# A change to a kernel

A Trainium2 kernel in raw Bass. Each change is traced through the code before it is run; then its result is given, and at the end why.

## The inputs

The reference program's inputs, by name, type and shape:

~~~text
x: float32 [32, 128, 128]
cond_256: float32 [32, 32]
L0_cond_Wq: float32 [128, 128]
L0_cond_Wk: float32 [128, 128]
L0_cond_Wv: float32 [128, 128]
L0_cond_Wo: float32 [128, 128]
L0_cond_g1w: float32 [128, 32]
L0_cond_g1b: float32 [128]
L0_cond_b1w: float32 [128, 32]
L0_cond_b1b: float32 [128]
L0_cond_g2w: float32 [128, 32]
L0_cond_g2b: float32 [128]
L0_cond_b2w: float32 [128, 32]
L0_cond_b2b: float32 [128]
L0_cond_gate_w: float32 [512, 128]
L0_cond_hid_w: float32 [512, 128]
L0_cond_out_w: float32 [128, 512]
~~~

## The kernel

This version passes the check below.

~~~python
from contextlib import ExitStack
import concourse.bass as bass
from concourse import mybir
ALU = mybir.AluOpType
ACT = mybir.ActivationFunctionType
AX = mybir.AxisListType
F32 = mybir.dt.float32
F32R = mybir.dt.float32r
BF16 = mybir.dt.bfloat16
EPS = 1e-6
def bass_cond_transformer_block(
    nc: bass.Bass,
    x: bass.AP,
    cond: bass.AP,
    mod_w: bass.AP,
    mod_b: bass.AP,
    attn_w: bass.AP,
    ffn_in_w: bass.AP,
    ffn_out_w: bass.AP,
    out: bass.AP,
):
    L, B, D = x.shape
    DT = cond.shape[0]
    H = 16
    DH = D // H
    HC = ffn_out_w.shape[1]
    NB = 4
    G = B // NB
    W = NB * L
    HALVES = 2
    HH = H // HALVES
    HQ = 4
    BEATS = 2 * NB
    BW = HALVES * HQ * L
    WIN = 2
    PB = NB // WIN
    PW = PB * L
    PIECES = WIN * HC
    VW = 32
    VROW = HH * VW + DH
    DEN = HALVES * DH
    PARTS = 3
    Q_PART = [0, 0, 0, 1, 1, 2]
    K_PART = [0, 1, 2, 0, 1, 0]
    NBUF = 3
    VBUF = 2
    PBUF = 3
    MB = NB // 2
    MROWS = H * MB
    HALF_ROWS = 64
    RAW_ROWS = 62
    SHIFT = RAW_ROWS
    STK = 16 * 2 * len(Q_PART)
    SCALE = float(DH) ** -0.5
    assert D == 128 and L == 128 and W == 512 and B % (2 * NB) == 0 and H * DH == D and HC == 4
    MEAN, INV1, SCALE1, XT1, HI1 = -30, -28, -26, -23, -15
    VALUE, KEY, QUERY = -7, -14, -13
    STACK = -12
    RAW, MAXT = -7, -3
    PV = 1
    OT, TR2, NORM, TRO, WO, X1, INV2, XT2, HI2, RESID = 2, 2, 2, 3, 3, 4, 5, 6, 7, 6
    FFN, OUT, FINAL, WSTEP = 10, 15, 17, HC + 1
    LAST = BEATS * (G - 1) + FINAL + WSTEP
    SPREAD = BEATS * G + RAW + 1 - FFN
    ctx = ExitStack()
    with ctx:
        def sb(name, shape, dt=F32):
            return ctx.enter_context(nc.sbuf_tensor(name, shape, dt))
        def bank(name, width=512):
            return ctx.enter_context(nc.psum_tensor(name, [128, width], F32))
        def sem(name):
            return ctx.enter_context(nc.semaphore(name))
        cond_s = sb("cond_s", [DT, B])
        mod_w_s = sb("mod_w_s", [DT, 4, D])
        mod_b_s = sb("mod_b_s", [D, 4])
        attn_w_s = sb("attn_w_s", [D, 4, D])
        ffn_in_s = sb("ffn_in_s", [D, 2, HC * 128])
        ffn_out_s = sb("ffn_out_s", [128, HC, D])
        qk_hi = sb("qk_hi", [D, 2, D], F32R)
        qk_lo = sb("qk_lo", [D, 2, D], F32R)
        ffn_hi = sb("ffn_hi", [D, 2, HC * 128], F32R)
        ffn_lo = sb("ffn_lo", [D, 2, HC * 128], F32R)
        mod = sb("mod", [D, 4, B])
        ident = sb("ident", [128, 128])
        mhalf = sb("mhalf", [128, NB])
        zero = sb("zero", [128, 1])
        ones = sb("ones", [H * NB, L], BF16)
        x_s = sb("x_s", [L, B * D])
        sqx = sb("sqx", [L, NB, D])
        sq1 = sb("sq1", [L, NB])
        ms1 = sb("ms1", [L, NB])
        inv1 = sb("inv1", [L, NB])
        xs1 = sb("xs1", [L, 2, NB, D])
        xn1 = sb("xn1", [D, 3, NB, L])
        xn1_hi = sb("xn1_hi", [D, W], F32R)
        xn1_lo = sb("xn1_lo", [D, W], F32R)
        qp = sb("qp", [D, 2, PARTS, W], BF16)
        kp = sb("kp", [D, 2, PARTS, W], BF16)
        q_rest = sb("q_rest", [D, W])
        k_rest = sb("k_rest", [D, W])
        qs = [sb(f"qs{u}", [128, HH, W], BF16) for u in range(NBUF)]
        ks = [sb(f"ks{u}", [128, HH, W], BF16) for u in range(NBUF)]
        va = [sb(f"va{u}", [L, NB, HALVES * VROW]) for u in range(VBUF)]
        nmax = [sb(f"nmax{u}", [L, 2 * 128]) for u in range(2)]
        shift = sb("shift", [MROWS, 2, 2, L], BF16)
        p_s = sb("p_s", [L, PBUF, BW])
        ot_s = sb("ot_s", [128, 2, 2 * L])
        rden = sb("rden", [L, H])
        o_s = sb("o_s", [L, D])
        oT_s = sb("oT_s", [D, L])
        x1 = sb("x1", [L, NB, D])
        sqx1 = sb("sqx1", [L, NB, D])
        ms2 = sb("ms2", [L, NB])
        inv2 = sb("inv2", [L, NB])
        xs2 = sb("xs2", [L, NB, D])
        xn2 = sb("xn2", [D, NB, L])
        xn2_hi = sb("xn2_hi", [D, NB, L], F32R)
        xn2_lo = sb("xn2_lo", [D, NB, L], F32R)
        th = sb("th", [128, 2, PW])
        gated = sb("gated", [128, PW])
        hT = sb("hT", [128, PIECES, PW])
        resid = sb("resid", [L, 2, NB, D])
        score = bank("score", BW)
        raw = bank("raw", BW)
        pv = bank("pv")
        tok = bank("tok")
        ffn = bank("ffn")
        proj = bank("proj")
        s_x = [sem("s_xin0"), sem("s_xin1")]
        s_xrest = sem("s_xrest")
        s_modw, s_modb, s_attnw = sem("s_modw"), sem("s_modb"), sem("s_attnw")
        s_ffnin, s_ffnout = sem("s_ffnin"), sem("s_ffnout")
        s_stack = [sem(f"s_stack{u}") for u in range(NBUF)]
        s_shiftrow = [[sem(f"s_shiftrow{u}{b}") for b in range(NB)] for u in range(NBUF)]
        s_out = sem("s_out")
        s_ident0, s_ident, s_mhalf, s_nmax0, s_ones, s_table = (sem("s_ident0"), sem("s_ident"), sem("s_mhalf"),
                                                                sem("s_nmax0"), sem("s_ones"), sem("s_table"))
        s_zero = sem("s_zero")
        s_va0 = [sem(f"s_va0{u}") for u in range(VBUF)]
        s_onerows = [sem(f"s_onerows{u}") for u in range(NBUF)]
        s_zeroq, s_zerok = [sem(f"s_zeroq{u}") for u in range(NBUF)], [sem(f"s_zerok{u}") for u in range(NBUF)]
        s_modp, s_mod, s_whi, s_wlo = sem("s_modp"), sem("s_mod"), sem("s_whi"), sem("s_wlo")
        s_sq1 = sem("s_sq1")
        s_ms1, s_inv1, s_xs1, s_xt1, s_xn1, s_hi1, s_lo1 = (sem("s_ms1"), sem("s_inv1"), sem("s_xs1"), sem("s_xt1"),
                                                            sem("s_xn1"), sem("s_hi1"), sem("s_lo1"))
        s_v, s_va = sem("s_v"), sem("s_va")
        s_q, s_qhi, s_qrest, s_qmid, s_qlo = sem("s_q"), sem("s_qhi"), sem("s_qrest"), sem("s_qmid"), sem("s_qlo")
        s_k, s_khi, s_krest, s_kmid, s_klo = sem("s_k"), sem("s_khi"), sem("s_krest"), sem("s_kmid"), sem("s_klo")
        s_raw, s_max, s_maxT, s_shi, s_slo = sem("s_raw"), sem("s_max"), sem("s_maxT"), sem("s_shi"), sem("s_slo")
        s_score, s_exp, s_pv, s_ot, s_tr2, s_rden = (sem("s_score"), sem("s_exp"), sem("s_pv"), sem("s_ot"),
                                                     sem("s_tr2"), sem("s_rden"))
        s_o, s_oTp, s_oT, s_wo, s_x1 = sem("s_o"), sem("s_oTp"), sem("s_oT"), sem("s_wo"), sem("s_x1")
        s_ms2, s_inv2, s_xs2, s_xt2, s_xn2, s_hi2, s_lo2 = (sem("s_ms2"), sem("s_inv2"), sem("s_xs2"), sem("s_xt2"),
                                                            sem("s_xn2"), sem("s_hi2"), sem("s_lo2"))
        s_up, s_tanh, s_gated, s_h, s_y, s_resid, s_fin = (sem("s_up"), sem("s_tanh"), sem("s_gated"), sem("s_h"),
                                                           sem("s_y"), sem("s_resid"), sem("s_fin"))
        def buf(g):
            return g % NBUF
        def stacked(g):
            return STK * (g // NBUF + 1)
        def shifted(g):
            return 32 * (g // NBUF + 1)
        def vbuf(g):
            return g % VBUF
        def tile_rows(e, n):
            return slice(HALF_ROWS * e, HALF_ROWS * e + n)
        def batch_cols(t):
            return slice((t // 2) * L, (t // 2) * L + L)
        def pair_cols(e, j):
            return slice((e * HQ + j) * L, (e * HQ + j + 1) * L)
        def due(T, first, n=1, every=1, since=0, floor=None):
            out = []
            for g in range(since, G):
                for i in range(n):
                    at = BEATS * g + first + every * i
                    if T == (at if floor is None else max(at, floor)):
                        out.append((g, i))
            return out
        def early(g):
            return g == 2
        def xt1_dst(g, b):
            if g < 2:
                return (score[:, 0:L], score[:, 512:512 + L], raw[:, 0:L], raw[:, 512:512 + L])[b]
            return (tok, ffn)[b % 2][:, 0:L] if early(g) else score[:, (b % 2) * 512:(b % 2) * 512 + L]
        def raw_dst(g, t):
            return score if g == 0 and t % 2 and t < BEATS - 1 else raw
        def key_dst(g):
            return pv if g == 1 else proj
        def query_dst(g):
            return (ffn, tok, proj)[min(g, 2)]
        def ffn_dst(n):
            return ffn[:] if n < SPREAD else (raw[:, 0:512], raw[:, 512:1024], ffn[:])[(n - SPREAD) % 3]
        def out_dst(g, w):
            return score[:, 0:512] if g == G - 1 and w == WIN - 1 else proj[:]
        def scores_in(T):
            return T if 0 <= T < BEATS * G else None
        def window_cols(g, w):
            return bass.ds(g * W + w * PB * D, PB * D)
        block = ctx.enter_context(nc.Block())
        @block.sync
        def _(sp):
            def stack_rows(g, dst, parts, part_of, part, ready):
                sp.wait_ge(ready, g + 1)
                for r in range(len(part_of)):
                    if part_of[r] == part:
                        sp.dma_start(dst[buf(g)][r::DH, :, :].rearrange("p h w -> p (h w)"),
                                     parts[:, g % 2, part, :]).then_inc(s_stack[buf(g)], 16)
            def shift_rows(g, half):
                for b in range(MB):
                    for i, ready in enumerate((s_shi, s_slo)):
                        sp.wait_ge(ready, 2 * g + half + 1)
                        sp.dma_start(qs[buf(g)][SHIFT + i::HALF_ROWS, :, (MB * half + b) * L:(MB * half + b + 1) * L],
                                     shift[H * b:H * (b + 1), half, i, :]).then_inc(
                                         s_shiftrow[buf(g)][MB * half + b], 16)
            def store(g, w):
                sp.wait_ge(s_fin, WIN * g + w + 1)
                sp.dma_start(out.rearrange("l b d -> l (b d)")[:, window_cols(g, w)],
                             x_s[:, window_cols(g, w)]).then_inc(s_out, 16)
            def stack(g):
                if g >= NBUF:
                    sp.wait_ge(s_score, BEATS * (g - NBUF + 1))
                else:
                    sp.wait_ge(s_zeroq[g], 1)
                    sp.wait_ge(s_zerok[g], 1)
                    sp.wait_ge(s_ones, 1)
                    for i in range(2):
                        sp.dma_start(ks[g][SHIFT + i::HALF_ROWS, :, :].rearrange("p h w -> p (h w)"),
                                     ones[:]).then_inc(s_onerows[g], 16)
                stack_rows(g, ks, kp, K_PART, 0, s_khi)
                if g == 0:
                    stack_rows(g, ks, kp, K_PART, 1, s_kmid)
                    stack_rows(g, ks, kp, K_PART, 2, s_klo)
                    stack_rows(g, qs, qp, Q_PART, 1, s_qmid)
                else:
                    stack_rows(g, qs, qp, Q_PART, 0, s_qhi)
                    stack_rows(g, ks, kp, K_PART, 1, s_kmid)
                    stack_rows(g, ks, kp, K_PART, 2, s_klo)
                    stack_rows(g, qs, qp, Q_PART, 1, s_qmid)
                stack_rows(g, qs, qp, Q_PART, 2, s_qlo)
            x_cols = x.rearrange("l b d -> l (b d)")
            sp.dma_start(x_s[:, 0:W], x_cols[:, 0:W]).then_inc(s_x[0], 16)
            sp.dma_start(mod_b_s[:], mod_b).then_inc(s_modb, 16)
            sp.dma_start(x_s[:, W:2 * W], x_cols[:, W:2 * W]).then_inc(s_x[1], 16)
            sp.dma_start(attn_w_s[:], attn_w).then_inc(s_attnw, 16)
            sp.dma_start(ffn_in_s[:], ffn_in_w).then_inc(s_ffnin, 16)
            sp.dma_start(ffn_out_s[:], ffn_out_w).then_inc(s_ffnout, 16)
            sp.dma_start(x_s[:, 2 * W:], x_cols[:, 2 * W:]).then_inc(s_xrest, 16)
            stack(0)
            stack(1)
            shift_rows(0, 0)
            for T in range(LAST + 1):
                for g, w in due(T, FINAL, WIN, WSTEP):
                    store(g, w)
                for g, half in due(T, MAXT, 2, HQ):
                    shift_rows(g, half)
                for g, _ in due(T, STACK, since=2):
                    stack(g)
            sp.wait_ge(s_out, 16 * WIN * G)
        @block.tensor
        def _(pe):
            def split_product(dst, w_hi, w_lo, v_hi, v_lo):
                pe.matmul(dst, w_hi, v_hi, start=True, stop=False)
                pe.matmul(dst, w_hi, v_lo, start=False, stop=False)
                return pe.matmul(dst, w_lo, v_hi, start=False, stop=True)
            def a_transpose(g, b, T=None):
                pe.wait_ge(s_xs1, g + 1)
                if T is not None:
                    if scores_in(T) is not None:
                        pe.wait_ge(s_exp, T + 1)
                elif g == 1:
                    pe.wait_ge(s_xn1, b + 1)
                elif early(g):
                    pe.wait_ge(s_xn1, NB * g + max(b - 1, 0))
                    pe.wait_ge(s_qrest, 2)
                pe.transpose(xt1_dst(g, b), xs1[:, g % 2, b, :], ident[:]).then_inc(s_xt1, 1)
            def a_values(g):
                pe.wait_ge(s_xn1, NB * (g + 1))
                if g == 0:
                    pe.wait_ge(s_attnw, 16)
                    pe.wait_ge(s_krest, 1)
                elif g == 1:
                    pe.wait_ge(s_va, 1)
                else:
                    pe.wait_ge(s_qrest, g + 1)
                if g >= 3:
                    pe.wait_ge(s_fin, WIN * (g - 3) + 1)
                for b in range(NB):
                    mm = pe.matmul(proj[:, b * L:(b + 1) * L], xn1[:, g % 3, b, :], attn_w_s[:, 2, :],
                                   start=True, stop=True)
                mm.then_inc(s_v, 1)
            def a_key(g):
                pe.wait_ge(s_lo1, 2 * (g + 1))
                if g == 0:
                    pe.wait_ge(s_wlo, 1)
                elif g > 1:
                    pe.wait_ge(s_va, g)
                split_product(key_dst(g)[:], qk_hi[:, 1, :], qk_lo[:, 1, :], xn1_hi[:], xn1_lo[:]).then_inc(s_k, 1)
            def a_query(g):
                if g == 1:
                    pe.wait_ge(s_mod, 4)
                elif g > 1:
                    pe.wait_ge(s_krest, g + 1)
                split_product(query_dst(g)[:], qk_hi[:, 0, :], qk_lo[:, 0, :], xn1_hi[:], xn1_lo[:]).then_inc(s_q, 1)
            def b_raw(g, t):
                if t == 0:
                    pe.wait_ge(s_stack[buf(g)], stacked(g))
                if g == 0:
                    if t == 0:
                        pe.wait_ge(s_xn1, 2 * NB)
                    if t == BEATS - 1:
                        pe.wait_ge(s_max, t)
                    elif t >= 2:
                        pe.wait_ge(s_max, t - 1)
                else:
                    pe.wait_ge(s_max, BEATS * g + t)
                for j in range(HQ):
                    for e in range(HALVES):
                        h8 = HQ * (t % 2) + j
                        mm = pe.matmul(raw_dst(g, t)[:, pair_cols(e, j)],
                                       qs[buf(g)][tile_rows(e, RAW_ROWS), h8, batch_cols(t)],
                                       ks[buf(g)][tile_rows(e, RAW_ROWS), h8, batch_cols(t)], start=True, stop=True)
                mm.then_inc(s_raw, 1)
            def b_maxT(g, half):
                pe.wait_ge(s_max, BEATS * g + HQ * (half + 1))
                if g == 0 and half == 0:
                    pe.wait_ge(s_nmax0, 2)
                    pe.wait_ge(s_krest, 2)
                pe.transpose(pv[:, 3 * L:4 * L], nmax[g % 2][:, half * 128:half * 128 + 128],
                             ident[:]).then_inc(s_maxT, 1)
            def c_score(g, t):
                if t % 2 == 0:
                    pe.wait_ge(s_shiftrow[buf(g)][t // 2], shifted(g))
                if t == 0 and g < NBUF:
                    pe.wait_ge(s_onerows[g], 32)
                if g == 0 and t == 0:
                    pe.wait_ge(s_max, BEATS - 2)
                for f, b in due(BEATS * g + t - 1, XT1, NB, 2, since=3):
                    pe.wait_ge(s_xn1, NB * f + b + 1)
                if BEATS * g + t > 0:
                    pe.wait_ge(s_exp, BEATS * g + t)
                for j in range(HQ):
                    for e in range(HALVES):
                        h8 = HQ * (t % 2) + j
                        mm = pe.matmul(score[:, pair_cols(e, j)],
                                       ks[buf(g)][tile_rows(e, HALF_ROWS), h8, batch_cols(t)],
                                       qs[buf(g)][tile_rows(e, HALF_ROWS), h8, batch_cols(t)], start=True, stop=True)
                mm.then_inc(s_score, 1)
            def c_pv(g, t, T):
                if t == 0:
                    pe.wait_ge(s_va, g + 1)
                pe.wait_ge(s_exp, BEATS * g + t + 1)
                for f, i in due(T - 1, XT2, NB, 2):
                    pe.wait_ge(s_xn2, NB * f + i + 1)
                for f, half in due(T - 1, MAXT, 2, HQ):
                    pe.wait_ge(s_slo, 2 * f + half + 1)
                for e in range(HALVES):
                    for j in range(HQ):
                        at = e * HH * VW + (HQ * (t % 2) + j) * VW
                        mm = pe.matmul(pv[VW * j:VW * j + VW, (t % 2) * L:(t % 2 + 1) * L],
                                       va[vbuf(g)][:, t // 2, at:at + VW], p_s[:, (BEATS * g + t) % PBUF, pair_cols(e, j)],
                                       start=(e == 0), stop=(e == HALVES - 1))
                mm.then_inc(s_pv, 1)
            def c_tr2(g, i):
                pe.wait_ge(s_ot, NB * g + i + 1)
                if NB * g + i > 0:
                    pe.wait_ge(s_x1, NB * g + i)
                for r in range(2):
                    mm = pe.transpose(tok[:, r * L:(r + 1) * L], ot_s[:, i % 2, r * L:(r + 1) * L], ident[:])
                mm.then_inc(s_tr2, 1)
            def c_tro(g, i):
                pe.wait_ge(s_o, NB * g + i + 1)
                pe.transpose(tok[:, 2 * L:3 * L], o_s[:], ident[:]).then_inc(s_oTp, 1)
            def c_wo(g, i):
                pe.wait_ge(s_oT, NB * g + i + 1)
                pe.matmul(tok[:, 3 * L:4 * L], oT_s[:], attn_w_s[:, 3, :], start=True, stop=True).then_inc(s_wo, 1)
            def d_xt2(g, i, T):
                pe.wait_ge(s_xs2, NB * g + i + 1)
                if g == G - 1 and i > 0:
                    pe.wait_ge(s_xn2, NB * g + i)
                for f, n in due(T, OT, NB, 2):
                    pe.wait_ge(s_ot, NB * f + n + 1)
                pe.transpose(pv[:, 2 * L:3 * L], xs2[:, i, :], ident[:]).then_inc(s_xt2, 1)
            def d_gate_up(g, p):
                w, ch = divmod(p, HC)
                if g == 0 and p == 0:
                    pe.wait_ge(s_wlo, 2)
                if ch == 0:
                    pe.wait_ge(s_lo2, NB * g + PB * (w + 1))
                n = PIECES * g + p
                if 0 < n < SPREAD:
                    pe.wait_ge(s_h, n)
                elif SPREAD <= n < SPREAD + 2:
                    pe.wait_ge(s_max, BEATS * G)
                elif n >= SPREAD + 2:
                    pe.wait_ge(s_h, n - 2)
                cs = slice(ch * 128, ch * 128 + 128)
                hi, lo = (x[:, PB * w:PB * (w + 1), :].rearrange("d b l -> d (b l)") for x in (xn2_hi, xn2_lo))
                split_product(ffn_dst(n)[:, 0:PW], ffn_hi[:, 0, cs], ffn_lo[:, 0, cs], hi, lo)
                split_product(ffn_dst(n)[:, PW:2 * PW], ffn_hi[:, 1, cs], ffn_lo[:, 1, cs], hi, lo).then_inc(s_up, 1)
            def d_out(g, w, half):
                if g == 0 and w == 0 and half == 0:
                    pe.wait_ge(s_ffnout, 16)
                if half == 0:
                    pe.wait_ge(s_qrest, min(g + 4 + w, G))
                    pe.wait_ge(s_va, min(g + 3 + w, G))
                    if g == G - 1 and w == WIN - 1:
                        pe.wait_ge(s_exp, BEATS * G)
                    elif g + w > 0:
                        pe.wait_ge(s_fin, WIN * g + w)
                pe.wait_ge(s_h, PIECES * g + HC * w + 2 * half + 2)
                for ch in (2 * half, 2 * half + 1):
                    for b in range(PB):
                        mm = pe.matmul(out_dst(g, w)[:, b * D:(b + 1) * D], hT[:, HC * w + ch, b * L:(b + 1) * L],
                                       ffn_out_s[:, ch, :], start=(ch == 0 and b == 0), stop=(ch == HC - 1),
                                       skip_group_check=True)
                mm.then_inc(s_y, 1)
            def unread_products(n):
                for _ in range(n):
                    pe.matmul(proj[:, 0:2 * D], qk_hi[:, 1, :], qk_hi[:].rearrange("d n e -> d (n e)"), start=True, stop=True)
            pe.wait_ge(s_modw, 32)
            for i in range(4):
                mm = pe.matmul(tok[:, i * B:(i + 1) * B], mod_w_s[:, i, :], cond_s[:], start=True, stop=True)
            mm.then_inc(s_modp, 1)
            pe.wait_ge(s_mod, 4)
            pe.wait_ge(s_ident, 1)
            for b in range(NB):
                a_transpose(0, b)
            a_key(0)
            a_query(0)
            for b in range(NB):
                a_transpose(1, b)
            pe.wait_ge(s_krest, 1)
            unread_products(24)
            a_key(1)
            a_query(1)
            b_raw(0, 0)
            b_raw(0, 1)
            unread_products(4)
            b_raw(0, 2)
            unread_products(4)
            b_raw(0, 3)
            unread_products(4)
            b_raw(0, 4)
            b_maxT(0, 0)
            b_raw(0, 5)
            a_transpose(2, 0)
            a_transpose(2, 1)
            a_values(0)
            a_transpose(2, 2)
            b_raw(0, 6)
            a_transpose(2, 3)
            for T in range(LAST + 1):
                for g, t in due(T, 0, BEATS):
                    c_score(g, t)
                for g, t in due(T, RAW, BEATS):
                    b_raw(g, t)
                for g, t in due(T, PV, BEATS):
                    c_pv(g, t, T)
                for g, i in due(T, TRO, NB, 2):
                    c_tro(g, i)
                for g, p in due(T, FFN, PIECES):
                    d_gate_up(g, p)
                for g, half in due(T, MAXT, 2, HQ):
                    b_maxT(g, half)
                for g, b in due(T, XT1, NB, 2, since=3):
                    a_transpose(g, b, T)
                for w in range(WIN):
                    for g, half in due(T, OUT + WSTEP * w, 2):
                        d_out(g, w, half)
                for g, i in due(T, WO, NB, 2):
                    c_wo(g, i)
                for g, i in due(T, XT2, NB, 2):
                    d_xt2(g, i, T)
                for g, i in due(T, TR2, NB, 2):
                    c_tr2(g, i)
                for g, _ in due(T, VALUE, since=1):
                    a_values(g)
                for g, _ in due(T, KEY, since=2):
                    a_key(g)
                for g, _ in due(T, QUERY, since=2):
                    a_query(g)
        @block.scalar
        def _(act):
            def a_mean(g):
                act.wait_ge(s_xrest, 16)
                act.wait_ge(s_inv1, g)
                for b in range(NB):
                    act.activation(sqx[:, b, :], x_s[:, bass.ds(g * W + b * D, D)], ACT.Square, scale=float(D) ** -0.5,
                                   accum_out=sq1[:, b:b + 1]).then_inc(s_sq1, 1)
            def a_norm(g, b):
                act.wait_ge(s_xt1, NB * g + b + 1)
                if b == 0 and g >= 3:
                    act.wait_ge(s_v, g - 2)
                    act.wait_ge(s_lo1, 2 * (g - 2))
                act.activation(xn1[:, g % 3, b, :], xt1_dst(g, b), ACT.Identity,
                               scale=mod[:, 0, bass.ds(g * NB + b, 1)],
                               bias=mod[:, 1, bass.ds(g * NB + b, 1)]).then_inc(s_xn1, 1)
            def a_values(g):
                act.wait_ge(s_v, g + 1)
                if g < VBUF:
                    act.wait_ge(s_va0[g], 3)
                else:
                    act.wait_ge(s_pv, BEATS * (g - VBUF + 1))
                heads = va[vbuf(g)][:].rearrange("l b (e q) -> l (b e) q", e=HALVES)[:, :, 0:HH * VW]
                act.activation(heads.rearrange("l n (h v) -> l n h v", v=VW)[:, :, :, 0:DH],
                               proj[:].rearrange("l (n h d) -> l n h d", h=HH, d=DH), ACT.Copy).then_inc(s_va, 1)
            def a_high(g, ready, src, dst, done):
                act.wait_ge(ready, g + 1)
                if g > 1:
                    act.wait_ge(s_stack[buf(g - 2)], stacked(g - 2))
                act.activation(dst[:, g % 2, 0, :], src[:], ACT.Copy).then_inc(done, 1)
            def a_middle(g, ready, rest, dst, done):
                act.wait_ge(ready, g + 1)
                act.activation(dst[:, g % 2, 1, :], rest[:], ACT.Copy).then_inc(done, 1)
            def c_exp(g, t):
                n = BEATS * g + t
                act.wait_ge(s_score, n + 1)
                if n >= PBUF:
                    act.wait_ge(s_pv, n - PBUF + 1)
                act.activation(p_s[:, n % PBUF, :], score[:], ACT.Exp, scale=SCALE).then_inc(s_exp, 1)
            def c_ot(g, i):
                act.wait_ge(s_pv, BEATS * g + 2 * i + 2)
                if NB * g + i >= 2:
                    act.wait_ge(s_tr2, NB * g + i - 1)
                act.activation(ot_s[:, i % 2, :], pv[:, 0:2 * L], ACT.Copy).then_inc(s_ot, 1)
            def c_oT(g, i):
                act.wait_ge(s_oTp, NB * g + i + 1)
                if NB * g + i > 0:
                    act.wait_ge(s_wo, NB * g + i)
                act.activation(oT_s[:], tok[:, 2 * L:3 * L], ACT.Copy).then_inc(s_oT, 1)
            def d_norm(g, i):
                act.wait_ge(s_xt2, NB * g + i + 1)
                if g > 0:
                    act.wait_ge(s_lo2, NB * (g - 1) + i + 1)
                act.activation(xn2[:, i, :], pv[:, 2 * L:3 * L], ACT.Identity,
                               scale=mod[:, 2, bass.ds(g * NB + i, 1)],
                               bias=mod[:, 3, bass.ds(g * NB + i, 1)]).then_inc(s_xn2, 1)
            def d_tanh(g, p):
                n = PIECES * g + p
                if n == 0:
                    act.wait_ge(s_table, 1)
                act.wait_ge(s_up, n + 1)
                if n >= 2:
                    act.wait_ge(s_gated, n - 1)
                act.activation(th[:, p % 2, :], ffn_dst(n)[:, 0:PW], ACT.Tanh, scale=0.5).then_inc(s_tanh, 1)
            def zero_fill(dst, done):
                act.activation(dst, zero[:].to_broadcast([128, dst.shape[1]]), ACT.Copy).then_inc(done, 1)
            def stack_high_queries():
                act.wait_ge(s_qhi, 1)
                act.wait_ge(s_zeroq[0], 1)
                for r in range(len(Q_PART)):
                    if Q_PART[r] == 0:
                        act.dma_start(qs[0][r::DH, :, :].rearrange("p h w -> p (h w)"),
                                      qp[:, 0, 0, :]).then_inc(s_stack[0], 16)
            act.dma_start(mod_w_s[:], mod_w).then_inc(s_modw, 16)
            act.dma_start(cond_s[:], cond).then_inc(s_modw, 16)
            act.wait_ge(s_mhalf, 1)
            act.activation(th[:, 0, 0:NB], mhalf[:], ACT.Exp).then_inc(s_table, 1)
            act.wait_ge(s_zero, 1)
            zero_fill(qs[1][:].rearrange("d h w -> d (h w)").bitcast(F32), s_zeroq[1])
            act.wait_ge(s_modp, 1)
            act.wait_ge(s_modb, 16)
            for i in range(4):
                act.activation(mod[:, i, :], tok[:, i * B:(i + 1) * B], ACT.Identity,
                               bias=mod_b_s[:, i:i + 1]).then_inc(s_mod, 1)
            act.wait_ge(s_mod, 4)
            for b in range(NB):
                a_norm(0, b)
            a_high(0, s_k, key_dst(0), kp, s_khi)
            a_middle(0, s_krest, k_rest, kp, s_kmid)
            a_high(0, s_q, query_dst(0), qp, s_qhi)
            a_norm(1, 0)
            a_norm(1, 1)
            a_middle(0, s_qrest, q_rest, qp, s_qmid)
            stack_high_queries()
            a_norm(1, 2)
            a_norm(1, 3)
            a_high(1, s_k, key_dst(1), kp, s_khi)
            a_high(1, s_q, query_dst(1), qp, s_qhi)
            a_middle(1, s_krest, k_rest, kp, s_kmid)
            a_middle(1, s_qrest, q_rest, qp, s_qmid)
            a_mean(2)
            a_mean(3)
            zero_fill(va[1][:].rearrange("l b v -> l (b v)"), s_va0[1])
            a_norm(2, 0)
            a_norm(2, 1)
            a_values(0)
            a_norm(2, 2)
            a_norm(2, 3)
            for T in range(LAST + 1):
                for g, _ in due(T, KEY + 1, since=2):
                    a_high(g, s_k, key_dst(g), kp, s_khi)
                for g, _ in due(T, QUERY + 1, since=2):
                    a_high(g, s_q, query_dst(g), qp, s_qhi)
                for g, t in due(T, 0, BEATS):
                    c_exp(g, t)
                for g, i in due(T, OT, NB, 2):
                    c_ot(g, i)
                for g, _ in due(T, KEY + 1, since=2):
                    a_middle(g, s_krest, k_rest, kp, s_kmid)
                for g, i in due(T, TRO, NB, 2):
                    c_oT(g, i)
                for g, p in due(T, FFN, PIECES):
                    d_tanh(g, p)
                for g, _ in due(T, MEAN, since=4):
                    a_mean(g)
                for g, i in due(T, XT2, NB, 2):
                    d_norm(g, i)
                for g, b in due(T, XT1, NB, 2, since=3):
                    a_norm(g, b)
                for g, _ in due(T, QUERY + 1, since=2):
                    a_middle(g, s_qrest, q_rest, qp, s_qmid)
                for g, _ in due(T, VALUE, since=1):
                    a_values(g)
        @block.vector
        def _(dve):
            def a_mean(g):
                dve.wait_ge(s_x[g], 16)
                dve.wait_ge(s_inv1, g)
                for b in range(NB):
                    xb = x_s[:, bass.ds(g * W + b * D, D)]
                    dve.scalar_tensor_tensor(out=sqx[:, b, :], in0=xb, scalar=1.0 / D, in1=xb,
                                             op0=ALU.mult, op1=ALU.mult, accum_out=sq1[:, b:b + 1]).then_inc(s_sq1, 1)
            def a_hi(g, n):
                dve.wait_ge(s_xn1, NB * g + 2 * n + 2)
                if n == 0 and g > 0:
                    dve.wait_ge(s_q, g)
                    dve.wait_ge(s_lo1, 2 * g)
                dve.tensor_copy(xn1_hi[:, 2 * n * L:2 * (n + 1) * L],
                                xn1[:, g % 3, 2 * n:2 * n + 2, :].rearrange("d b l -> d (b l)")).then_inc(s_hi1, 1)
            def a_rest(g, src, parts, rest, high, lowest, done):
                dve.wait_ge(high, g + 1)
                if g > 0:
                    dve.wait_ge(lowest, g)
                dve.tensor_tensor(rest[:], src[:], parts[:, g % 2, 0, :], ALU.subtract).then_inc(done, 1)
            def lowest_first(rest, parts, mid, done):
                dve.wait_ge(mid, 1)
                dve.tensor_tensor(parts[:, 0, 2, :], rest[:], parts[:, 0, 1, :], ALU.subtract).then_inc(done, 1)
            def scale_first(g):
                dve.wait_ge(s_inv1, g + 1)
                dve.tensor_tensor(xs1[:, g], x_s[:, g * W:(g + 1) * W].rearrange("l (b d) -> l b d", b=NB),
                                  inv1[:].unsqueeze(2).to_broadcast([L, NB, D]), ALU.mult).then_inc(s_xs1, 1)
            def lo_first(n):
                dve.wait_ge(s_hi1, n + 1)
                at = slice(2 * n * L, 2 * (n + 1) * L)
                dve.tensor_tensor(xn1_lo[:, at], xn1[:, 0, 2 * n:2 * n + 2, :].rearrange("d b l -> d (b l)"),
                                  xn1_hi[:, at].bitcast(F32), ALU.subtract).then_inc(s_lo1, 1)
            def b_max(g, t):
                dve.wait_ge(s_raw, BEATS * g + t + 1)
                if t == 0:
                    if g == 0:
                        dve.wait_ge(s_nmax0, 2)
                    if g >= 2:
                        dve.wait_ge(s_maxT, 2 * (g - 1))
                at = 128 * (t // HQ) + H * (t // 2 % MB)
                heads = nmax[g % 2][:, at:at + H].rearrange("l (e q j) -> l e q j", e=HALVES, q=2)
                dve.tensor_reduce(heads[:, :, t % 2, :],
                                  raw_dst(g, t)[:].rearrange("l (e j m) -> l e j m", e=HALVES, j=HQ),
                                  AX.X, ALU.max, negate=True).then_inc(s_max, 1)
            def b_shift(g, half):
                dve.wait_ge(s_maxT, 2 * g + half + 1)
                if g > 0:
                    for b in range(MB):
                        dve.wait_ge(s_shiftrow[buf(g - 1)][MB * half + b], shifted(g - 1))
                dve.tensor_copy(shift[:, half, 0, :], pv[0:MROWS, 3 * L:4 * L]).then_inc(s_shi, 1)
                dve.wait_ge(s_shi, 2 * g + half + 1)
                dve.tensor_tensor(shift[:, half, 1, :], pv[0:MROWS, 3 * L:4 * L], shift[:, half, 0, :],
                                  ALU.subtract).then_inc(s_slo, 1)
            def c_norm(g, i):
                n = NB * g + i
                dve.wait_ge(s_tr2, n + 1)
                heads = tok[:, 0:2 * L].rearrange("l (q v) -> l q v", v=VW)
                dve.reciprocal(rden[:].rearrange("l (q e) -> l q e", e=HALVES),
                               heads[:, :, DEN:DEN + HALVES]).then_inc(s_rden, 1)
                dve.wait_ge(s_rden, n + 1)
                if n > 0:
                    dve.wait_ge(s_oTp, n)
                dve.tensor_tensor(o_s[:].rearrange("l (q e d) -> l q e d", e=HALVES, d=DH),
                                  heads[:, :, 0:DEN].rearrange("l q (e d) -> l q e d", e=HALVES),
                                  rden[:].rearrange("l (q e) -> l q e", e=HALVES).unsqueeze(3).to_broadcast(
                                      [L, H // HALVES, HALVES, DH]), ALU.mult).then_inc(s_o, 1)
            def c_x1(g, i):
                n = NB * g + i
                dve.wait_ge(s_wo, n + 1)
                if g > 0:
                    dve.wait_ge(s_xs2, n - NB + 1)
                    if i == 0:
                        dve.wait_ge(s_resid, WIN * g)
                dve.tensor_tensor(x1[:, i, :], tok[:, 3 * L:4 * L], x_s[:, bass.ds(g * W + i * D, D)],
                                  ALU.add).then_inc(s_x1, 1)
                dve.wait_ge(s_x1, n + 1)
                dve.tensor_tensor_reduce(sqx1[:, i, :], x1[:, i, :], x1[:, i, :], 1.0 / D, EPS, ALU.mult, ALU.add,
                                         ms2[:, i:i + 1]).then_inc(s_ms2, 1)
            def d_hi(g, i):
                dve.wait_ge(s_xn2, NB * g + i + 1)
                if g > 0:
                    dve.wait_ge(s_up, PIECES * (g - 1) + HC * (i // PB + 1))
                    dve.wait_ge(s_lo2, NB * (g - 1) + i + 1)
                dve.tensor_copy(xn2_hi[:, i, :], xn2[:, i, :]).then_inc(s_hi2, 1)
            def d_hidden(g, p):
                n = PIECES * g + p
                w, ch = divmod(p, HC)
                dve.wait_ge(s_tanh, n + 1)
                if n > 0:
                    dve.wait_ge(s_h, n)
                dve.scalar_tensor_tensor(out=gated[:], in0=th[:, p % 2, :], scalar=1.0, in1=ffn_dst(n)[:, 0:PW],
                                         op0=ALU.add, op1=ALU.mult).then_inc(s_gated, 1)
                dve.wait_ge(s_gated, n + 1)
                if g > 0:
                    dve.wait_ge(s_y, 2 * WIN * (g - 1) + 2 * w + ch // 2 + 1)
                dve.scalar_tensor_tensor(out=hT[:, p, :], in0=gated[:], scalar=0.5, in1=ffn_dst(n)[:, PW:2 * PW],
                                         op0=ALU.mult, op1=ALU.mult).then_inc(s_h, 1)
            def d_final(g, w):
                dve.wait_ge(s_y, 2 * WIN * g + 2 * w + 2)
                dve.wait_ge(s_resid, WIN * g + w + 1)
                dve.tensor_tensor(x_s[:, window_cols(g, w)], out_dst(g, w)[:, 0:PB * D],
                                  resid[:, g % 2, PB * w:PB * (w + 1), :].rearrange("l b d -> l (b d)"),
                                  ALU.add).then_inc(s_fin, 1)
            def zero_queries(u):
                dve.memset(qs[u][:].bitcast(F32), 0.0).then_inc(s_zeroq[u], 1)
            def zero_values(u):
                dve.memset(va[u][:], 0.0).then_inc(s_va0[u], 1)
            dve.memset(ones[:], 1.0).then_inc(s_ones, 1)
            zero_queries(0)
            a_mean(0)
            scale_first(0)
            a_mean(1)
            dve.wait_ge(s_attnw, 16)
            dve.tensor_copy(qk_hi[:], attn_w_s[:, 0:2, :]).then_inc(s_whi, 1)
            for n in range(2):
                a_hi(0, n)
                lo_first(n)
            scale_first(1)
            a_rest(0, key_dst(0), kp, k_rest, s_khi, s_klo, s_krest)
            a_rest(0, query_dst(0), qp, q_rest, s_qhi, s_qlo, s_qrest)
            a_hi(1, 0)
            lowest_first(q_rest, qp, s_qmid, s_qlo)
            a_hi(1, 1)
            zero_values(0)
            a_rest(1, key_dst(1), kp, k_rest, s_khi, s_klo, s_krest)
            a_rest(1, query_dst(1), qp, q_rest, s_qhi, s_qlo, s_qrest)
            for t in range(HQ):
                b_max(0, t)
            b_shift(0, 0)
            for t in range(HQ, BEATS - 1):
                b_max(0, t)
            for T in range(LAST + 1):
                for g, w in due(T, FINAL, WIN, WSTEP):
                    d_final(g, w)
                for g, i in due(T, X1, NB, 2):
                    c_x1(g, i)
                for g, i in due(T, HI2, NB, 2):
                    d_hi(g, i)
                for g, _ in due(T, QUERY + 1, since=2):
                    a_rest(g, query_dst(g), qp, q_rest, s_qhi, s_qlo, s_qrest)
                for g, _ in due(T, KEY + 1, since=2):
                    a_rest(g, key_dst(g), kp, k_rest, s_khi, s_klo, s_krest)
                for g, t in due(T, RAW, BEATS):
                    b_max(g, t)
                for g, half in due(T, MAXT, 2, HQ):
                    b_shift(g, half)
                if T == HQ:
                    dve.wait_ge(s_ffnin, 16)
                    dve.tensor_copy(ffn_hi[:], ffn_in_s[:]).then_inc(s_whi, 1)
                for g, p in due(T, FFN, PIECES):
                    d_hidden(g, p)
                for g, i in due(T, NORM, NB, 2):
                    c_norm(g, i)
                for g, _ in due(T, HI1, since=2):
                    a_hi(g, 0)
                    a_hi(g, 1)
        @block.gpsimd
        def _(pool):
            def a_inv(g):
                pool.wait_ge(s_sq1, NB * (g + 1))
                pool.tensor_scalar(ms1[:], sq1[:], EPS, None, ALU.add).then_inc(s_ms1, 1)
                pool.wait_ge(s_ms1, g + 1)
                if g > 0:
                    pool.wait_ge(s_xs1, g)
                pool.tensor_tensor(inv1[:], ms1[:], mhalf[:], ALU.pow).then_inc(s_inv1, 1)
            def a_scale(g):
                pool.wait_ge(s_inv1, g + 1)
                if g > 1:
                    pool.wait_ge(s_xt1, NB * (g - 1))
                pool.tensor_tensor(xs1[:, g % 2], x_s[:, bass.ds(g * W, W)].rearrange("l (b d) -> l b d", b=NB),
                                   inv1[:].unsqueeze(2).to_broadcast([L, NB, D]), ALU.mult).then_inc(s_xs1, 1)
            def a_lo(g, n):
                pool.wait_ge(s_hi1, 2 * g + n + 1)
                if n == 0 and g > 0:
                    pool.wait_ge(s_q, g)
                at = slice(2 * n * L, 2 * (n + 1) * L)
                pool.tensor_tensor(xn1_lo[:, at], xn1[:, g % 3, 2 * n:2 * n + 2, :].rearrange("d b l -> d (b l)"),
                                   xn1_hi[:, at].bitcast(F32), ALU.subtract).then_inc(s_lo1, 1)
            def a_lowest(g, rest, parts, mid, done):
                pool.wait_ge(mid, g + 1)
                if g > 1:
                    pool.wait_ge(s_stack[buf(g - 2)], stacked(g - 2))
                pool.tensor_tensor(parts[:, g % 2, 2, :], rest[:], parts[:, g % 2, 1, :],
                                   ALU.subtract).then_inc(done, 1)
            def d_inv(g, i):
                n = NB * g + i
                pool.wait_ge(s_ms2, n + 1)
                if n > 0:
                    pool.wait_ge(s_xs2, n)
                pool.tensor_tensor(inv2[:, i:i + 1], ms2[:, i:i + 1], mhalf[:, 0:1], ALU.pow).then_inc(s_inv2, 1)
            def d_scale(g, i):
                pool.wait_ge(s_inv2, NB * g + i + 1)
                if g > 0:
                    pool.wait_ge(s_xt2, NB * (g - 1) + i + 1)
                pool.tensor_tensor(xs2[:, i, :], x1[:, i, :], inv2[:, i:i + 1].to_broadcast([L, D]),
                                   ALU.mult).then_inc(s_xs2, 1)
            def d_lo(g, i):
                pool.wait_ge(s_hi2, NB * g + i + 1)
                if g > 0:
                    pool.wait_ge(s_up, PIECES * (g - 1) + HC * (i // PB + 1))
                pool.tensor_tensor(xn2_lo[:, i, :], xn2[:, i, :], xn2_hi[:, i, :].bitcast(F32),
                                   ALU.subtract).then_inc(s_lo2, 1)
            def d_resid(g, w):
                pool.wait_ge(s_x1, NB * g + PB * (w + 1))
                if g > 1:
                    pool.wait_ge(s_fin, WIN * (g - 2) + w + 1)
                pool.tensor_tensor(resid[:, g % 2, PB * w:PB * (w + 1), :], x1[:, PB * w:PB * (w + 1), :],
                                   x_s[:, window_cols(g, w)].rearrange("l (b d) -> l b d", b=PB),
                                   ALU.add).then_inc(s_resid, 1)
            def zero_keys(u):
                pool.memset(ks[u][:].bitcast(F32), 0.0).then_inc(s_zerok[u], 1)
            def zero_queries(u):
                pool.memset(qs[u][:].bitcast(F32), 0.0).then_inc(s_zeroq[u], 1)
            def surround_values(u):
                pool.wait_ge(s_va0[u], 1)
                for e in range(HALVES):
                    heads = va[u][:, :, e * HH * VW:(e + 1) * HH * VW].rearrange("l b (h v) -> l b h v", v=VW)
                    pool.memset(heads[:, :, :, DEN + e:DEN + e + 1], 1.0).then_inc(s_va0[u], 1)
            pool.memset(mhalf[:], -0.5).then_inc(s_mhalf, 1)
            pool.memset(ident[:], 0.0).then_inc(s_ident0, 1)
            pool.memset(nmax[0][:], 0.0).then_inc(s_nmax0, 1)
            pool.memset(nmax[1][:], 0.0).then_inc(s_nmax0, 1)
            pool.memset(zero[:], 0.0).then_inc(s_zero, 1)
            pool.wait_ge(s_ident0, 1)
            pool.affine_select(out=ident[:], in_=ident[:], compare_op=ALU.not_equal, fill=1.0, base=0,
                               pattern=[[-1, 128]], channel_multiplier=1).then_inc(s_ident, 1)
            zero_keys(0)
            zero_keys(1)
            pool.wait_ge(s_mhalf, 1)
            a_inv(0)
            a_inv(1)
            pool.wait_ge(s_whi, 1)
            pool.tensor_tensor(qk_lo[:], attn_w_s[:, 0:2, :], qk_hi[:].bitcast(F32), ALU.subtract).then_inc(s_wlo, 1)
            a_lowest(0, k_rest, kp, s_kmid, s_klo)
            a_lo(1, 0)
            a_lo(1, 1)
            a_lowest(1, k_rest, kp, s_kmid, s_klo)
            a_lowest(1, q_rest, qp, s_qmid, s_qlo)
            surround_values(0)
            a_inv(2)
            a_scale(2)
            a_inv(3)
            a_scale(3)
            zero_queries(2)
            zero_keys(2)
            surround_values(1)
            for T in range(LAST + 1):
                for g, i in due(T, INV2, NB, 2):
                    d_inv(g, i)
                    d_scale(g, i)
                for g, i in due(T, HI2, NB, 2):
                    d_lo(g, i)
                for g, w in due(T, RESID, WIN, HC):
                    d_resid(g, w)
                for g, _ in due(T, KEY + 1, since=2):
                    a_lowest(g, k_rest, kp, s_kmid, s_klo)
                for g, _ in due(T, QUERY + 1, since=2):
                    a_lowest(g, q_rest, qp, s_qmid, s_qlo)
                for g, _ in due(T, HI1, since=2):
                    a_lo(g, 0)
                    a_lo(g, 1)
                if T == HQ + 1:
                    pool.wait_ge(s_whi, 2)
                    pool.tensor_tensor(ffn_lo[:], ffn_in_s[:], ffn_hi[:].bitcast(F32), ALU.subtract).then_inc(s_wlo, 1)
                for g, _ in due(T, INV1, since=4):
                    a_inv(g)
                for g, _ in due(T, SCALE1, since=4):
                    a_scale(g)
def kernel(x, cond_256, L0_cond_Wq, L0_cond_Wk, L0_cond_Wv, L0_cond_Wo, L0_cond_g1w, L0_cond_g1b, L0_cond_b1w,
           L0_cond_b1b, L0_cond_g2w, L0_cond_g2b, L0_cond_b2w, L0_cond_b2b, L0_cond_gate_w, L0_cond_hid_w,
           L0_cond_out_w):
    import numpy as np
    import concourse.bacc as bacc
    from concourse.bass_utils import run_bass_kernel_spmd
    heads, dim = 16, 128
    x, cond = np.asarray(x), np.asarray(cond_256)
    wq, wk, wv, wo = (np.asarray(w) for w in (L0_cond_Wq, L0_cond_Wk, L0_cond_Wv, L0_cond_Wo))
    def half_dim_head(w):
        return w.reshape(2, heads // 2, dim // heads, dim).transpose(0, 2, 1, 3).reshape(dim, dim)
    def pair_rows(w):
        return w.reshape(2, 2, heads // 4, dim // heads, dim).transpose(1, 2, 0, 3, 4).reshape(dim, dim)
    hid = np.asarray(L0_cond_gate_w).shape[0]
    arrays = {
        "x": x.transpose(1, 0, 2),
        "cond": cond.T,
        "mod_w": np.stack([np.asarray(w).T for w in (L0_cond_g1w, L0_cond_b1w, L0_cond_g2w, L0_cond_b2w)], axis=1),
        "mod_b": np.stack([np.asarray(b) for b in (L0_cond_g1b, L0_cond_b1b, L0_cond_g2b, L0_cond_b2b)], axis=1),
        "attn_w": np.stack([half_dim_head(wq).T, half_dim_head(wk).T, wv.T, pair_rows(wo.T)], axis=1),
        "ffn_in_w": np.stack([np.asarray(L0_cond_gate_w).T, np.asarray(L0_cond_hid_w).T], axis=1),
        "ffn_out_w": np.asarray(L0_cond_out_w).T.reshape(hid // 128, 128, dim).transpose(1, 0, 2),
    }
    arrays = {f"in_{n}": np.ascontiguousarray(a) for n, a in arrays.items()}
    nc = bacc.Bacc("TRN2", target_bir_lowering=False, num_devices=1)
    aps = [nc.dram_tensor(n, a.shape, mybir.dt.from_np(a.dtype), kind="ExternalInput").ap() for n, a in arrays.items()]
    batch, length, _ = x.shape
    out = nc.dram_tensor("out_y", (length, batch, dim), F32, kind="ExternalOutput").ap()
    bass_cond_transformer_block(nc, *aps, out)
    r = run_bass_kernel_spmd(nc, [arrays], core_ids=[0])
    return np.ascontiguousarray(r.results[0]["out_y"].transpose(1, 0, 2))
~~~

## The check

Each version is built for the chip and then run in the instruction-level simulator with its race detector on. The run must end, and the outputs must be finite and agree with the reference within bounds. A version can fail by a data race, a semaphore race, a deadlock, NaN or inf, wrong values, a read of memory that it has not written, or a refusal by the build. The simulator fills memory that was never written with NaN and refuses most reads of bytes that still belong to an earlier tile.

## Change 1, to the kernel above

~~~diff
--- before.py
+++ after.py
@@ -57,9 +57,9 @@
     VALUE, KEY, QUERY = -7, -14, -13
     STACK = -12
     RAW, MAXT = -7, -3
-    PV = 1
+    PV = 2
     OT, TR2, NORM, TRO, WO, X1, INV2, XT2, HI2, RESID = 2, 2, 2, 3, 3, 4, 5, 6, 7, 6
-    FFN, OUT, FINAL, WSTEP = 10, 15, 17, HC + 1
+    FFN, OUT, FINAL, WSTEP = 10, 15, 16, HC + 2
     LAST = BEATS * (G - 1) + FINAL + WSTEP
     SPREAD = BEATS * G + RAW + 1 - FFN
     ctx = ExitStack()
@@ -349,7 +349,7 @@
                 if t == 0:
                     pe.wait_ge(s_va, g + 1)
                 pe.wait_ge(s_exp, BEATS * g + t + 1)
-                for f, i in due(T - 1, XT2, NB, 2):
+                for f, i in due(T - 2, XT2, NB, 2):
                     pe.wait_ge(s_xn2, NB * f + i + 1)
                 for f, half in due(T - 1, MAXT, 2, HQ):
                     pe.wait_ge(s_slo, 2 * f + half + 1)
@@ -454,19 +454,23 @@
                     c_score(g, t)
                 for g, t in due(T, RAW, BEATS):
                     b_raw(g, t)
-                for g, t in due(T, PV, BEATS):
-                    c_pv(g, t, T)
+                for g, i in due(T, PV, NB, 2):
+                    c_pv(g, 2 * i, T)
+                    c_pv(g, 2 * i + 1, T)
                 for g, i in due(T, TRO, NB, 2):
                     c_tro(g, i)
                 for g, p in due(T, FFN, PIECES):
                     d_gate_up(g, p)
                 for g, half in due(T, MAXT, 2, HQ):
+                    for f, i in due(T - 1, XT2, NB, 2):
+                        pe.wait_ge(s_xn2, NB * f + i + 1)
                     b_maxT(g, half)
                 for g, b in due(T, XT1, NB, 2, since=3):
                     a_transpose(g, b, T)
                 for w in range(WIN):
-                    for g, half in due(T, OUT + WSTEP * w, 2):
-                        d_out(g, w, half)
+                    for g, _ in due(T, OUT + WSTEP * w):
+                        d_out(g, w, 0)
+                        d_out(g, w, 1)
                 for g, i in due(T, WO, NB, 2):
                     c_wo(g, i)
                 for g, i in due(T, XT2, NB, 2):
~~~

### Trace

1. Hunks, in order.
- `PV` 1→2. `FINAL` 17→16 and `WSTEP` 5→6. `LAST` stays 8(G-1)+22, and `SPREAD` uses none of them.
- `c_pv`: the `s_xn2` wait looks at `due(T - 2, XT2, ...)`. Bank `pv`.
- PE loop: `c_pv` is issued as pairs (2i, 2i+1) at T=8g+2+2i. Bank `pv`, `p_s`, `s_pv`.
- `b_maxT` gains a wait on `s_xn2` for `due(T - 1, XT2, ...)`.
- `d_out` issues both halves at 8g+15 (w=0) and 8g+21 (w=1). Bank `proj` (`score` for the last window), `hT`, `s_y`. `FINAL` falls at 8g+16 and 8g+22, in Vector's `d_final` and in the sync `store`.

2. Pair schedule. Index n=8g+t formerly ran at T=n+1. Now indices T-2 and T-1 run at even T, from T=2 (0,1) through T=8g+8 (8g+6, 8g+7), and last at T=8G. Every index is issued once and in order, so counts of `s_pv` keep their meaning.

3. Does `p_s` with PBUF=3 still suffice, and does it deadlock? `c_exp` at n waits `s_pv >= n-2`, meaning index n-3 is done.
- n=3: needs index 0, issued at T=2. PE reaches that after `c_score(0,2)`, which needs `s_exp >= 2`.
- n=4: needs index 1, also T=2.
- n=5: needs index 2, from T=4. That pair waits `s_exp >= 4`, which exps 0..3 satisfy.
- In general, odd n needs the first of the pair issued at T=n-1, and even n the second of the pair issued at T=n-2. Neither pair needs exp n. Slot n%3 is rewritten only after its reader ended. No cycle.

4. `c_ot(g,i)` runs at T=8g+2+2i after `c_exp(T)` and waits `s_pv >= 8g+2i+2`, which the pair of the same T supplies. The pair needs only exp T-1. Could the next pair overwrite pv[:, 0:256] while ScalarE reads it? `c_tr2` on PE at the same T has `pe.wait_ge(s_ot, NB * g + i + 1)`, and the next pair is at T+2. That line orders the read before the write.

5. Bank `pv`, columns 256:384. `d_xt2` writes at T=8g+6+2i (even), and ScalarE's `d_norm` reads. The next PE writes are:
- `b_maxT` at odd T+1 (8g-3 or 8g+1): the inserted loop with `due(T - 1, XT2...)` waits for that `s_xn2`.
- otherwise the pair at T+2: `due(T - 2, XT2...)` covers it. Example: xt2(0,0) at T=6, no maxT at 7, pair at T=8 waits `s_xn2 >= 1`. xt2(0,1) at T=8 is followed by maxT(1,1) at T=9, which waits `s_xn2 >= 2`.
- Tail: xt2(G-1,·) is at 8(G-1)+6, 8, 10, 12. The pair at +8 waits for the first. For i>0, `if g == G - 1 and i > 0` waits for its predecessor. For g=G-2 the last xt2 is at 8(G-1)+4, and a pair at +6 follows.
Also, `d_xt2` against `c_ot` in the same bank: `due(T, OT, NB, 2)` waits `s_ot`, at the same even T as the pair.

6. Bank `pv`, columns 384:512. `b_maxT` at odd T is read twice by Vector's `b_shift`. The next PE write is the pair at T+1, which waits `s_slo` through `due(T - 1, MAXT, 2, HQ)`. With the pairs at even T the offset still matches. First: maxT(0,1) at T=1, pair at T=2 waits `s_slo >= 2`. Last: maxT at 8(G-1)+1, pair at 8(G-1)+2. Thus neither ScalarE read overlaps a Vector read of the bank: `c_ot` follows a pair that saw `s_slo`, and `b_shift` follows a maxT that saw `s_xn2` and, through `c_tr2` at T-1, `s_ot`.

7. At T=1 no pair now precedes maxT(0,1). What keeps it off the reads of b_shift(0,0)? `c_score(0,0)` waited `s_shiftrow[0][0] >= 32`; its second DMA is issued after `s_slo >= 1`. Both reads are finished.

8. Accumulation in the pair. For each t, e=0 has start on four quadrants and e=1 adds. The Trainium skill's PSUM page states that first_mm clears bits of the bank × quadrant and leaves data. The odd t therefore clears only bits, not the data of finished columns 0:128, and its own sums are not interrupted.

9. `va`: ScalarE's `a_values(g)`, g≥2, at T=8g-7 waits `s_pv >= 8(g-1)`. Group g-2's last pair is at T=8g-8 as before. At T=1, `a_values(1)` needs no pv. The reading pair has `s_va >= g+1` before t=0, and `a_transpose` at odd T needs exp T, which step 3 shows is reachable.

10. `d_out` and `hT`. At 8g+15 the halves need `s_h` 8g+2 and 8g+4, produced at T=8g+11 and 8g+13. At 8g+21 they need 8g+8, produced at T=17. In reverse, `d_hidden(g,4)` at T=8g+14 waits `s_y >= 4(g-1)+3`; its producer moved from 8g+12 to 8g+13. Is that a cycle? `d_out(g-1,1)` needs `s_fin >= 2g-1` (8g+8), `s_qrest` g+4 (Vector T=8g+12) and `s_va` g+3 (T=8g+9). All precede T=14 on Vector. It closes without a cycle.

11. Bank `proj`. In the loop over T the writers are `a_key` at T≡2 mod 8, `a_query` (g≥2) ≡3, `d_out` w1 ≡5, w0 ≡7, `a_values` ≡1.
- d_out(g,0): `s_qrest >= g+4` (a_rest at 8g+12), `s_va >= g+3` (8g+9), `s_fin >= 2g` (8g+14).
- a_values(g) at 8g-7: `s_fin >= 2(g-3)+1`, supplied at Vector T=8g-8; the w=0 final read of `proj` is over before it writes.
- d_out(g,1) at 8g+21: `s_qrest >= g+5`, from T=8g+20.
- d_out(g+1,0) at 8g+23: `s_fin >= 2g+2`, from T=8g+22.
Both halves are adjacent, so nothing clears bits between ch 1 and ch 2. The start is only at ch 0, b 0.

12. `d_final(g,0)` at T=8g+16 stands first in Vector's iteration. It needs `s_y >= 4g+2`, from PE T=8g+15. PE through T=8g+15 needs Vector results only up to T=8g+15. `c_tr2` at T=8g+16 needs `c_x1` of T=8g+16, after `d_final`, but PE's `d_out` has already issued. `s_resid >= 2g+1` comes at Pool T=8g+6. `d_final`'s write to `x_s` follows `s_resid`; Vector's own `c_x1` reads feed `s_x1`, on which resid waits. Store order on sync relative to `shift_rows` (T≡1,5) and `stack` (≡4) is unchanged.

13. Last window: `score` is the destination at 8(G-1)+21, after `s_exp >= 8G`. Final and store are at 8(G-1)+22 = LAST, so all 2G stores are issued and `16 * WIN * G` is met.

14. Weighing: no uncovered access and no cycle was found. The riskiest new access is `b_maxT` writing bank `pv` at odd T with no PV step ahead of it while `d_norm` may read. The added `pe.wait_ge(s_xn2, NB * f + i + 1)` closes it, and the T-2 wait, with `if g == G - 1 and i > 0` in the tail, closes the remaining cases. No operand or shape changed. The forecast is that the version will pass.

Verdict before the run: it passes the check (chance of passing: 94 in 100).

### Result

The version passed the check. It also gave the right result on a Trainium2 chip.

## Why change 1 passed

A near version failed with a data race:

~~~text
PsumBankConflict: PSUM bank conflict (core 0): PE WRITE(pv) and the earlier Activation READ(pv) both use PSUM bank 4, partitions 0-31, and nothing orders them: the earlier instruction is Activation instruction #72 and engine PE is only synchronized with Activation instructions through #71.
Prior Instruction I-3740 : ACT Activation wait:S[s_xt2]>=2 out=[dt.float32@xn2_set+128:[[512, 128], [1, 128]]] in=[dt.float32@pv_set+256:[[512, 128], [1, 128]], dt.float32@mod_set+97:[[128, 128], [1, 1]], dt.float32@mod_set+65:[[128, 128], [1, 1]], 0] func=ActivationFunctionType.Identity  update:S[s_xn2]++1
[cut]
~~~

From that version to this one:

~~~diff
--- before.py
+++ after.py
@@ -463,4 +463,6 @@
                     d_gate_up(g, p)
                 for g, half in due(T, MAXT, 2, HQ):
+                    for f, i in due(T - 1, XT2, NB, 2):
+                        pe.wait_ge(s_xn2, NB * f + i + 1)
                     b_maxT(g, half)
                 for g, b in due(T, XT1, NB, 2, since=3):
~~~

The weakest place is PSUM bank `pv` at odd T. Before the change, `c_pv` ran at every T and its `due(T - 1, XT2, NB, 2)` wait on `s_xn2` came before `b_maxT` in the same trip. With pairs only at even T, that cover is gone at odd T.

The near version shows the gap. The unordered read carries `wait:S[s_xt2]>=2`, reads `pv_set+256` and writes `xn2_set+128`, so it is `d_norm(0, 1)`. Its transpose is issued at T=8. The next PE write to `pv` is at T=9, where 8·1-3+4=9, so it is likely `b_maxT(1, 1)`, since the message does not print the PE instruction. It writes columns 384:512 while the read takes 256:384. The message's rule counts the bank, and the Trainium skill's PSUM page likewise puts collisions at bank × quadrant, whatever the columns.

The only differing lines are the inner loop with `pe.wait_ge(s_xn2, NB * f + i + 1)`. At T=9 it waits for `s_xn2 >= 2`, which that very read raises. Where no `b_maxT` intervenes, as after T=6, `due(T - 2, XT2, NB, 2)` in `c_pv` holds the next pair back.

The trace in hindsight. Step 5 decided it. It gives the T=8, T=9, `s_xn2 >= 2` case that the near version's message matches, and step 14 names the same line as the riskiest place. One slip: step 10 says "All precede T=14 on Vector", but `s_va` is raised by ScalarE's `a_values`, there at 8g+9. The absence of a cycle stands. Step 10 also drops the group offset: "T=14" should read 8g+14, and "produced at T=17" should read 8g+17, where `s_h` reaches 8g+8; the first half at 8g+21 needs only 8g+6. These other counts hold on recount: pairs end at T=8G, `s_fin >= 2g` comes from 8g+14, and `LAST` is 8(G-1)+22. No step rested on left-out lines. The pass settles in the simulator the `p_s` depth of step 3 and the `proj` ordering of step 11. The right result on the chip is a separate run.

To carry over. When a PE step that ran on every trip is moved to alternate trips, list the waits it carried and check that each remaining write to the same PSUM bank on the skipped trips still waits for the other engines' reads, even at disjoint columns.
